# Reordering of the tensor engine's per-head attention work through order strings, with a later row-maximum on the vector engine for short tiles

A Trainium2 kernel in raw Bass, reviewed for correctness before it was run.

## The reference

~~~python
import numpy as np
import jax
import jax.numpy as jnp
def _softmax(x, axis=-1):
    return jax.nn.softmax(x, axis=axis)
def _gelu(x):
    return jax.nn.gelu(x, approximate=True)
def _silu(x):
    return jax.nn.silu(x)
def _sigmoid(x):
    return jax.nn.sigmoid(x)
def _layernorm(x, axis=-1, eps=1e-05):
    m = jnp.mean(x, axis=axis, keepdims=True)
    v = jnp.var(x, axis=axis, keepdims=True)
    return (x - m) / jnp.sqrt(v + eps)
def _scatter_add(tgt, idx, src, axis=0):
    return tgt.at[idx].add(src)
def _segment_sum(src, seg, n):
    return jax.ops.segment_sum(src, seg, n)
kernel_name = 'mk_adaln_d1_jaxref_r4_19d30b'
def setup_inputs(seed: int=0):
    np.random.seed(seed)
    _w = jnp.asarray
    def _L0_attn_setup():
        import jax, jax.numpy as jnp
        import numpy as np
        import math
        N_HEAD = 16
        HEAD_QKV = 256
        WM_DECAY_LENGTH = 512
        WM_DECAY_RATE = 1.0
        WM_ECHOIC = 16
        def decay_weight_matrix(n):
            dl = WM_DECAY_LENGTH - WM_ECHOIC + 1
            nums = jnp.linspace(0.0, 1.0, dl)
            decay_values = 1.0 - jnp.power(nums, 1.0 / (np.e * WM_DECAY_RATE))
            decay_values = jnp.concatenate([jnp.ones(WM_ECHOIC - 1), decay_values])
            decay_values = decay_values[:n]
            idx = jnp.arange(n)[:, None] - jnp.arange(n)[None, :]
            mat = decay_values[jnp.clip(idx, 0, n - 1)]
            return jnp.tril(mat).astype(jnp.float32)
        key = jax.random.key(seed)
        k1, k2, k3 = jax.random.split(key, 3)
        B, T, C = (2, 512, 256)
        x = jax.random.normal(k1, (B, T, C), dtype=jnp.float32)
        W_attn = jax.random.normal(k2, (C, 3 * HEAD_QKV), dtype=jnp.float32) * (1.0 / math.sqrt(C))
        W_proj = jax.random.normal(k3, (HEAD_QKV, C), dtype=jnp.float32) * (1.0 / math.sqrt(HEAD_QKV))
        return {'x': x, 'W_attn': W_attn, 'W_proj': W_proj}
    _L0_attn_in = _L0_attn_setup()
    def _L0_ffn_setup():
        import jax, jax.numpy as jnp
        import numpy as np
        ALPHA = 1.0
        key = jax.random.key(seed)
        ks = jax.random.split(key, 7)
        B, S, IN, OUT = (8, 2048, 256, 256)
        RANK, DDIM, UDIM = (4, 100, 50)
        return {'hidden_states': jax.random.normal(ks[0], (B, S, IN), dtype=jnp.float32), 'W': jax.random.normal(ks[1], (OUT, IN), dtype=jnp.float32) * 0.02, 'b': jax.random.normal(ks[2], (OUT,), dtype=jnp.float32) * 0.02, 'lora_down': jax.random.normal(ks[3], (RANK, DDIM), dtype=jnp.float32) * 0.1, 'lora_up': jax.random.normal(ks[4], (UDIM, RANK), dtype=jnp.float32) * 0.1, 'down_aux': jax.random.normal(ks[5], (DDIM, IN), dtype=jnp.float32) * 0.03, 'up_aux': jax.random.normal(ks[6], (OUT, UDIM), dtype=jnp.float32) * 0.03}
    _L0_ffn_in = _L0_ffn_setup()
    _L0_c = _w((lambda *s: np.random.randn(*s).astype(np.float32) * 0.05)(1, 256))
    _L0_wmod = _w((lambda *s: np.random.randn(*s).astype(np.float32) * 0.05)(256, 6 * 256) * 256 ** (-0.5))
    _d = {'L0_attn_x': _L0_attn_in['x'], 'L0_attn_W_attn': _L0_attn_in['W_attn'], 'L0_attn_W_proj': _L0_attn_in['W_proj'], 'L0_ffn_W': _L0_ffn_in['W'], 'L0_ffn_b': _L0_ffn_in['b'], 'L0_ffn_lora_down': _L0_ffn_in['lora_down'], 'L0_ffn_lora_up': _L0_ffn_in['lora_up'], 'L0_ffn_down_aux': _L0_ffn_in['down_aux'], 'L0_ffn_up_aux': _L0_ffn_in['up_aux'], 'L0_c': _L0_c, 'L0_wmod': _L0_wmod}
    _x0 = _d['L0_attn_x']
    _d['L0_attn_x'] = jax.random.normal(jax.random.fold_in(jax.random.key(seed), 1), (1, 4096, 256), dtype=_x0.dtype)
    del _x0
    return _d
def reference(L0_attn_x, L0_attn_W_attn, L0_attn_W_proj, L0_ffn_W, L0_ffn_b, L0_ffn_lora_down, L0_ffn_lora_up, L0_ffn_down_aux, L0_ffn_up_aux, L0_c, L0_wmod):
    def _L0_attn_ref(x, W_attn, W_proj):
        import jax, jax.numpy as jnp
        import numpy as np
        import math
        N_HEAD = 16
        HEAD_QKV = 256
        WM_DECAY_LENGTH = 512
        WM_DECAY_RATE = 1.0
        WM_ECHOIC = 16
        def decay_weight_matrix(n):
            dl = WM_DECAY_LENGTH - WM_ECHOIC + 1
            nums = jnp.linspace(0.0, 1.0, dl)
            decay_values = 1.0 - jnp.power(nums, 1.0 / (np.e * WM_DECAY_RATE))
            decay_values = jnp.concatenate([jnp.ones(WM_ECHOIC - 1), decay_values])
            decay_values = decay_values[:n]
            idx = jnp.arange(n)[:, None] - jnp.arange(n)[None, :]
            mat = decay_values[jnp.clip(idx, 0, n - 1)]
            return jnp.tril(mat).astype(jnp.float32)
        B, T, C = x.shape
        hd = HEAD_QKV // N_HEAD
        qkv = x @ W_attn
        q, k, v = jnp.split(qkv, 3, axis=-1)
        q = q.reshape(B, T, N_HEAD, hd).transpose(0, 2, 1, 3)
        k = k.reshape(B, T, N_HEAD, hd).transpose(0, 2, 1, 3)
        v = v.reshape(B, T, N_HEAD, hd).transpose(0, 2, 1, 3)
        att = jnp.einsum('bhqd,bhkd->bhqk', q, k) * (1.0 / math.sqrt(hd))
        causal = jnp.tril(jnp.ones((T, T), dtype=bool))
        att = jnp.where(causal, att, -jnp.inf)
        att = jax.nn.softmax(att, axis=-1)
        att = att * decay_weight_matrix(T)
        y = jnp.einsum('bhqk,bhkd->bhqd', att, v)
        y = y.transpose(0, 2, 1, 3).reshape(B, T, HEAD_QKV)
        return y @ W_proj
    def _L0_ffn_ref(hidden_states, W, b, lora_down, lora_up, down_aux, up_aux):
        import jax, jax.numpy as jnp
        import numpy as np
        ALPHA = 1.0
        lilora_weight = up_aux @ (lora_up @ (lora_down @ down_aux))
        base = jnp.einsum('bsi,oi->bso', hidden_states, W) + b
        delta = jnp.einsum('bsi,oi->bso', hidden_states, lilora_weight)
        return base + ALPHA * delta
    x = L0_attn_x
    mod = (_silu(L0_c) @ L0_wmod).reshape(L0_c.shape[0], 6, 1, -1)
    sa, ca, ga, sb, cb, gb = (mod[:, 0], mod[:, 1], mod[:, 2], mod[:, 3], mod[:, 4], mod[:, 5])
    ga = (2 * (ga >= 0) - 1) * jnp.maximum(jnp.abs(ga), 0.25)
    gb = (2 * (gb >= 0) - 1) * jnp.maximum(jnp.abs(gb), 0.25)
    h = _layernorm(x, axis=-1) * (1 + ca) + sa
    x = x + ga * _L0_attn_ref(h, L0_attn_W_attn, L0_attn_W_proj)
    h = _layernorm(x, axis=-1) * (1 + cb) + sb
    x = x + gb * _L0_ffn_ref(h, L0_ffn_W, L0_ffn_b, L0_ffn_lora_down, L0_ffn_lora_up, L0_ffn_down_aux, L0_ffn_up_aux)
    return x
_drawn_inputs = setup_inputs
def setup_inputs(seed=0):
    import zlib
    import numpy as np
    out = dict(_drawn_inputs(seed))
    spreads = {}
    factors = {'L0_attn_W_attn': 4.512,
     'L0_attn_W_proj': 4.462,
     'L0_ffn_b': 200.0,
     'L0_ffn_lora_down': 8.0,
     'L0_ffn_lora_up': 8.0,
     'L0_ffn_down_aux': 8.0,
     'L0_ffn_up_aux': 8.0,
     'L0_ffn_W': 8.0}
    for name, (base, spread) in spreads.items():
        noise = np.random.default_rng([zlib.crc32(name.encode()), seed]).standard_normal(out[name].shape)
        drawn = base * np.exp(spread * noise) if base else spread * noise
        out[name] = jnp.asarray(drawn.astype(out[name].dtype))
    for name, factor in factors.items():
        out[name] = (out[name] * factor).astype(out[name].dtype)
    return out
~~~

## The kernel before

This version passed the check below.

Parts that the change does not touch are left out, as marked.

~~~python
import concourse.bass as bass
from concourse import mybir
from contextlib import ExitStack
def kernel_body(nc, x, w_attn, w_proj, ffn_wT, ffn_b, lora_downT, lora_upT, down_aux, up_auxT,
                            cond_cols, w_mod, ident_in, causal_in, decay_cols, out):
    fp32 = mybir.dt.float32
    bf16 = mybir.dt.bfloat16
    ALU = mybir.AluOpType
    ACT = mybir.ActivationFunctionType
    AX_X = mybir.AxisListType.X
    P = 128
    T, C = x.shape
    CH = C // P
    NT = T // P
    NH, HD = 16, 16
    PARTS = 3
    PAIRS = [(0, 0), (0, 1), (0, 2), (1, 0), (1, 1), (2, 0)]
    SROWS = len(PAIRS) * HD
    G = 4
    GT = G * P
    NG = NT // G
    EPS = 1e-5
    BANK = 512
    CW = 2 * BANK
    RING = 3
    WIN = 5
    VR = 8
    SCORE_SCALE = -0.25
    SUM_LIMIT = 1e37
    def chunks(i):
        return -(-(i + 1) * P // CW)
    def chunk_keys(i, c):
        n = (i + 1) * P
        return max(0, n - CW * (c + 1)), n - CW * c
    def blocks(i):
        return min(WIN, i + 1)
    def jobs(i):
        nb = blocks(i)
        return [(0, min(3, nb))] + ([(3, nb)] if nb > 3 else [])
    NCMAX = chunks(NT - 1)
    first_multi = min(i for i in range(NT) if chunks(i) > 1)
    chunk_base = [0]
    for i in range(NT):
        chunk_base.append(chunk_base[-1] + NH * chunks(i))
    older_base = [0]
    for i in range(NT):
        older_base.append(older_base[-1] + NH * (chunks(i) - 1))
    jobs_base = [0]
    for i in range(NT):
        jobs_base.append(jobs_base[-1] + len(jobs(i)) * NH)
    class Unit:
        def __init__(self, i, q, s):
            self.i, self.q, self.s = i, q, s
            self.h = q * 3 + s
            self.nc = chunks(i)
            self.buf = (i * NH + s) % RING
            self.jobs = jobs(i)
        def chunk(self, c):
            return self.h * self.nc + (chunk_base[self.i] + c)
        def units(self):
            return self.h + self.i * NH
        def older(self, c):
            return self.h * (self.nc - 1) + (older_base[self.i] + c - 1)
        def place(self, c):
            if self.nc <= 2:
                return (self.i * NH + self.s - c) % RING
            return 0 if c == 0 else 1 + (c - 1) % 2
        def place_free(self, c):
            prev = self.back(1)
            if self.nc == 1:
                n = self.chunk(0) - (RING - 1)
                return None if isinstance(n, int) and n <= 0 else n
            if self.nc == 2:
                return prev.chunk(0) + c
            if c == 0:
                return prev.chunk(0) + 1
            if c <= 2:
                last = max(range(1, prev.nc), key=lambda k: (prev.nc > 2 and k % 2 == c % 2, k))
                return prev.chunk(last) + 1
            return self.chunk(c - 2) + 1
        def slot(self):
            return (self.s - 1) % 3
        def groups_before_reuse(self):
            if isinstance(self.h, int) and self.h < 2:
                return self.i * GROUPS
            return self.q + (self.i * GROUPS + 1 + (self.s - 1) // 3)
        def groups_issued(self):
            if isinstance(self.h, int) and self.h < 2:
                return self.i * GROUPS + self.h
            return self.q + (self.i * GROUPS + (self.s + 2) // 3)
        def all_jobs(self):
            return self.h * len(self.jobs) + jobs_base[self.i]
        def back(self, lag):
            if isinstance(self.q, int):
                h = self.h - lag
                i = self.i
                if h < 0:
                    h, i = h + NH, i - 1
                return Unit(i, h // 3, h % 3) if i >= 0 else None
            s = self.s - lag
            return Unit(self.i, self.q + s // 3, s % 3)
    PEEL = 4
    def tile_units(eng, i, body):
        for h in range(PEEL):
            body(Unit(i, h // 3, h % 3), h)
        with eng.Fori(0, (NH - PEEL) // 3) as k:
            for r in range(3):
                s = PEEL + r
                body(Unit(i, k + s // 3, s % 3), None)
    TLAG = 2
    GROUPS = 1 + (NH - 1) // 3
    def paired(eng, n, body):
        for g in (0, 1):
            body(g, g, 0, g, n - 1 - g)
        with eng.Fori(1, n // 2 - 1) as k:
            for b in range(2):
                body(k * 2 + b, b, k, 2, 2)
        for g in (n - 2, n - 1):
            body(g, g % 2, g // 2, 2, n - 1 - g)
    parts_d = nc.dram_tensor("parts_d", [PARTS, 2, C, T], bf16, kind="Internal").ap()
    v_d = nc.dram_tensor("v_d", [T, C], fp32, kind="Internal").ap()
    y_d = nc.dram_tensor("y_d", [T, C], fp32, kind="Internal").ap()
# ... lines 123 to 127 left out
    with ctx:
        def sb(name, shape, dt, scope=ctx):
            return scope.enter_context(nc.sbuf_tensor(name, shape, dt))
        def sem(name):
            return ctx.enter_context(nc.semaphore(name))
# ... lines 133 to 166 left out
        with s1:
# ... lines 168 to 200 left out
            pt_ps = s1.enter_context(nc.psum_tensor("pt_ps", [P, CH, GT], fp32))
            kq_ps = s1.enter_context(nc.psum_tensor("kq_ps", [P, 4, GT], fp32))
            v_ps = s1.enter_context(nc.psum_tensor("v_ps", [P, G, C], fp32))
            w_ps = kq_ps
            KQ_OFF = [C, C + P, 0, P]
            SHIFT_A, SCALE_A, SHIFT_B, SCALE_B = range(4)
            MOD_OF = [0, 1, 3, 4]
# ... lines 208 to 212 left out
            def _(sp):
# ... lines 214 to 225 left out
                def body(g, b, k, first, last):
                    tok = bass.ds(g * GT, GT)
                    if last >= 2:
                        sp.wait_ge(xn_ready, g + 1)
                        load_x(g + 2, b)
                    for n, ready in ((0, high_ready), (None, v_out), (1, mid_ready), (2, low_ready)):
                        sp.wait_ge(ready, g + 1)
                        if n is None:
                            sp.dma_start(v_tiles[:, bass.ds(g * G, G), :], v_sb).then_inc(v_stored[b], 16)
                            continue
# ... lines 236 to 242 left out
                for g in range(NG):
                    body(g, g % 2, g // 2, min(g, 2), min(NG - 1 - g, 2))
                sp.wait_ge(k_loaded, 16 * len(PAIRS) * NG)
                for b in range(2):
                    sp.wait_ge(v_stored[b], 16 * (NG // 2))
# ... lines 248 to 292 left out
            def _(dve):
# ... lines 294 to 306 left out
                for cc in range(CH):
                    n = step(nc.vector.tensor_scalar(sil_bc[:, cc, :], ones_t[:], sil[:, cc:cc + 1], None, ALU.mult))
                assert n == V_SIL
                dve.wait_ge(pe_step, PE_MOD)
# ... lines 311 to 314 left out
                for a, v in ((0, SHIFT_A), (1, SHIFT_B)):
                    for cc in range(CH):
                        n = step(nc.vector.tensor_scalar(sh_bc[:, a, cc, :], ones_t[:], mod_c[:, v, cc:cc + 1], None, ALU.mult))
                assert n == V_SH
                for v in (SCALE_A, SCALE_B):
                    serial(nc.vector.tensor_scalar_add(mod_c[:, v, :], mod_c[:, v, :], 1.0))
                dve.wait_ge(pe_step, PE_BIAS)
                for cc in range(CH):
                    step(nc.vector.tensor_scalar(wa_f[:, cc, 0:C], wa[:, cc, 0:C], mod_c[:, SCALE_A, cc:cc + 1],
                                                 SCORE_SCALE, ALU.mult, ALU.mult))
                    step(nc.vector.tensor_scalar(wa_f[:, cc, C:3 * C], wa[:, cc, C:3 * C],
                                                 mod_c[:, SCALE_A, cc:cc + 1], None, ALU.mult))
                step(nc.vector.tensor_copy(kq_bias[:, 0:2], w_ps[:, 2, 0:2]))
                step(nc.vector.tensor_scalar(kq_bias[:, 2:4], w_ps[:, 2, 2:4], SCORE_SCALE, None, ALU.mult))
                serial(nc.vector.tensor_copy(v_bias[:], w_ps[:, 1, 0:C]))
                assert steps[0] == V_BIAS
# ... lines 331 to 469 left out
        def attention(full):
            tag = "full_" if full else "fast_"
            s2 = ExitStack()
            q_loaded = [sem(tag + f"q_loaded{b}") for b in range(2)]
# ... lines 474 to 493 left out
            with s2:
# ... lines 495 to 501 left out
                TC = 32
# ... lines 503 to 514 left out
                s_ps = s2.enter_context(nc.psum_tensor(tag + "s_ps", [P, RING, CW], fp32))
                t_ps = s2.enter_context(nc.psum_tensor(tag + "t_ps", [P, 2, BANK], fp32))
# ... lines 517 to 519 left out
                def _(sp):
# ... lines 521 to 526 left out
                            sp.wait_ge(head_ready, NH * (2 * m - 2))
                            if older_base[2 * m - 2] > 0:
                                sp.wait_ge(older_ready, older_base[2 * m - 2])
                        for j, (qp, _) in enumerate(PAIRS):
                            sp.dma_start(q_stack[HD * j:HD * (j + 1), m % 2, :, :],
                                         parts_d[qp, 1, :, 2 * P * m:2 * P * (m + 1)].rearrange("(h d) t -> d h t", d=HD)
                                         ).then_inc(q_loaded[m % 2], 16)
                        if m >= VR // 2:
                            sp.wait_ge(staged, GROUPS * (2 * m - VR + WIN + 1))
                        sp.dma_start(vals[:, (2 * m) % VR:(2 * m) % VR + 2, :], v_tiles[:, 2 * m:2 * m + 2, :]
                                     ).then_inc(vals_loaded[m % 2], 16)
                        for i in (2 * m - 4, 2 * m - 3):
                            if i >= 0:
                                store_y(i)
                    for i in range(NT - 4, NT):
                        store_y(i)
                    for b in range(2):
                        sp.wait_ge(y_stored[b], 16 * (NT // 2))
                def score_chunk(pe, u, c):
                    k0, k1 = chunk_keys(u.i, c)
                    b = u.place(c)
                    need = u.place_free(c)
                    if need is not None:
                        pe.wait_ge(exp_done, need)
                    q = q_stack[:, (u.i // 2) % 2, u.h, P * (u.i % 2):P * (u.i % 2 + 1)]
                    for o in range(0, k1 - k0, BANK):
                        n = min(BANK, k1 - k0 - o)
                        diag = c == 0 and k0 + o + n == k1
                        last = nc.tensor.matmul(s_ps[:, b, o:o + n], q, k_stack[:, u.h, k0 + o:k0 + o + n],
                                                start=True, stop=not diag)
                        if diag:
                            last = nc.tensor.matmul(s_ps[:, b, o + n - P:o + n], ident_b[:], causal[:], start=False, stop=True)
                    last.then_inc(head_ready if c == 0 else older_ready, 1)
                def transpose_job(pe, u, j):
                    if j == 0:
                        pe.wait_ge(exp_done, u.chunk(0) + 1)
                    prev = u.back(1)
                    if prev is not None and j < len(prev.jobs):
                        pe.wait_ge(job_out, prev.all_jobs() + (j + 1))
                    if j == 0 and isinstance(u.h, int) and u.h == 1 and u.i > 0:
                        pe.wait_ge(y_out, u.i)
                    if j == 1:
                        pe.wait_ge(group_out, u.groups_issued())
                    w0 = min(CW, (u.i + 1) * P)
                    b0, b1 = u.jobs[j]
                    for b in range(b0, b1):
                        lo = w0 - P * (blocks(u.i) - b)
                        last = nc.tensor.transpose(t_ps[:, j, P * (b - b0):P * (b - b0 + 1)], probs[:, u.buf, lo:lo + P], ident[:])
                    last.then_inc(job_ready, 1)
                def group_heads(u):
                    return [u] if isinstance(u.h, int) and u.h == 0 else [u.back(2), u.back(1), u]
                def values_group(pe, u, b0=0, b1=WIN):
                    n = u.q + u.i * GROUPS
                    if b0 == 0:
                        after = Unit(u.i, u.q, u.s + 1)
                        pe.wait_ge(job_out, after.all_jobs())
                        pe.wait_ge(staged, n + 1)
                        if not (isinstance(n, int) and n == 0):
                            pe.wait_ge(group_out, n)
                    heads = group_heads(u)
                    vs = vstage0 if len(heads) == 1 else vstage
                    nb = blocks(u.i)
                    for b in range(b0, min(b1, nb)):
                        for j, v in enumerate(heads):
                            last = nc.tensor.matmul(g_ps[TC * j:TC * (j + 1), 0:P], vs[:, b, j, :],
                                                    probsT[:, v.slot(), b, :], start=(b == 0), stop=(b == nb - 1))
                    if b1 >= nb:
                        last.then_inc(group_done, 1)
                def turn_back(pe, i):
                    last_t = Unit(i + 1, 0, 0) if i + 1 < NT else Unit(i, (NH - 1) // 3, (NH - 1) % 3)
                    pe.wait_ge(job_out, last_t.all_jobs() + 1)
                    pe.wait_ge(group_out, GROUPS * (i + 1))
                    for g in range(GROUPS):
                        w = TC if g == 0 else 3 * TC
                        o = 0 if g == 0 else TC + 3 * TC * (g - 1)
                        last = nc.tensor.transpose(t_ps[:, 0, o:o + w], yT_sb[0:w, g, :], ident[0:w, 0:w])
                    last.then_inc(back_ready, 1)
                @block.tensor
                def _(pe):
                    def body(u, peeled):
                        t = u.back(TLAG)
                        if peeled == 0 and u.i % 2 == 0:
                            pe.wait_ge(q_loaded[(u.i // 2) % 2], 96 * (u.i // 4 + 1))
                        prev = u.back(1)
                        older = list(range(1, prev.nc)) if prev is not None else []
                        for c in older[0:2]:
                            score_chunk(pe, prev, c)
                        if peeled == 2 and u.i > 0:
                            group = Unit(u.i - 1, (NH - 1) // 3, 0)
                        elif peeled == 3:
                            group = Unit(u.i, 0, 0)
                        else:
                            group = u.back(3) if peeled is None and u.s == 0 else None
                        SPLIT = 2
                        early = group is not None and prev.nc > 2 and blocks(group.i) > SPLIT and peeled != 3
                        if early:
                            values_group(pe, group, 0, SPLIT)
                        score_chunk(pe, u, 0)
                        if early:
                            for c in older[2:]:
                                score_chunk(pe, prev, c)
                            values_group(pe, group, SPLIT)
                        if peeled == 3 and u.i > 0:
                            turn_back(pe, u.i - 1)
                        if group is not None and not early:
                            values_group(pe, group)
                        if t is not None:
                            transpose_job(pe, t, 0)
                        if not early:
                            for c in older[2:]:
                                score_chunk(pe, prev, c)
                        if t is not None and len(t.jobs) > 1:
                            transpose_job(pe, t, 1)
                    for i in range(NT):
                        tile_units(pe, i, body)
                    for c in range(1, NCMAX):
                        score_chunk(pe, Unit(NT - 1, (NH - 1) // 3, (NH - 1) % 3), c)
                    for h in (NH - 2, NH - 1):
                        for j in range(2):
                            transpose_job(pe, Unit(NT - 1, h // 3, h % 3), j)
                    values_group(pe, Unit(NT - 1, (NH - 1) // 3, 0))
                    turn_back(pe, NT - 1)
                    if not full:
                        pe.wait_ge(t_step, worst_steps)
                        nc.tensor.transpose(t_ps[0:1, 1, 0:P], worst_row[:], ident[:]).then_inc(worst_ready, 1)
                @block.scalar
                def _(act):
                    def exponential(u, c):
                        k0, k1 = chunk_keys(u.i, c)
                        b = u.place(c)
                        if full:
                            act.wait_ge(max_ready, u.chunk(c) + 1)
                        elif c == 0:
                            act.wait_ge(max_ready, u.units() + 1)
                        else:
                            act.wait_ge(older_ready, u.older(c) + 1)
                        par = u.i % 2
                        cm = c if full else 0
                        dst = src = s_ps[:, b, 0:k1 - k0]
                        if c == 0:
                            old = u.back(RING)
                            if old is not None:
                                act.wait_ge(job_ready, old.all_jobs() + len(old.jobs))
                            dst = probs[:, u.buf, 0:k1 - k0]
                        nc.scalar.activation(dst, src, ACT.Exp, bias=negmax[:, par, u.h, cm:cm + 1], scale=-1.0,
                                             accum_out=sums[:, par, u.h, c:c + 1]).then_inc(exp_done, 1)
                    def weights(i):
                        act.wait_ge(spread_ready, i + 1 - first_multi)
                        n = chunks(i)
                        nc.scalar.activation(weight[:, :, 0:n], spread[:, :, 0:n], ACT.Exp).then_inc(weight_ready, 1)
                    def body(u, peeled):
                        for c in range(u.nc):
                            exponential(u, c)
                        if full and peeled == 0 and u.i > 0 and chunks(u.i - 1) > 1:
                            weights(u.i - 1)
                    for i in range(NT):
                        tile_units(act, i, body)
                    if full:
                        weights(NT - 1)
                @block.gpsimd
                def _(pool):
                    nc.gpsimd.memset(vstage0[:], 0.0).then_inc(zeroed, 1)
                    nc.gpsimd.memset(vstage[:], 0.0).then_inc(zeroed, 1)
                    pool.wait_ge(zeroed, 2)
                    def stage(i, q, heads):
                        nb = blocks(i)
                        kt = i + 1 - nb
                        vs, h = (vstage0, 0) if heads == 1 else (vstage, q * 3 + 1)
                        done = 0
                        while done < nb:
                            r = (kt + done) % VR
                            n = min(nb - done, VR - r)
                            src = vals[:, r:r + n, bass.ds(h * HD, heads * HD)].rearrange("p b (j d) -> p b j d", d=HD)
                            last = nc.gpsimd.tensor_copy(vs[:, done:done + n, :, 0:HD], src)
                            done += n
                        last.then_inc(staged, 1)
                    def last_group(i):
                        pool.wait_ge(group_done, GROUPS * i + GROUPS - 1)
                        stage(i, GROUPS - 2, 3)
                    def body(u, peeled):
                        if peeled == 0 and u.i > 0:
                            last_group(u.i - 1)
                        if peeled == 1:
                            if u.i % 2 == 0:
                                pool.wait_ge(vals_loaded[(u.i // 2) % 2], 16 * (u.i // 4 + 1))
                            stage(u.i, 0, 1)
                        if peeled is None and u.s == 1:
                            k = u.q - 1
                            pool.wait_ge(group_done, k + (GROUPS * u.i + 1))
                            stage(u.i, k, 3)
                    for i in range(NT):
                        tile_units(pool, i, body)
                    last_group(NT - 1)
                tsteps = [0]
                @block.vector
                def _(dve):
                    dve.wait_ge(decay_loaded, 16)
                    def serial(ins):
                        tsteps[0] += 1
                        ins.then_inc(t_step, 1)
                        dve.wait_ge(t_step, tsteps[0])
                    def evacuate(u, j):
                        if u is None or j >= len(u.jobs):
                            return
                        if j == 0:
                            need = u.groups_before_reuse()
                            if not isinstance(need, int) or need > 0:
                                dve.wait_ge(group_done, need)
                        dve.wait_ge(job_ready, u.all_jobs() + (j + 1))
                        b0, b1 = u.jobs[j]
                        src = t_ps[:, j, 0:P * (b1 - b0)].rearrange("p (b q) -> p b q", q=P)
                        d0 = WIN - blocks(u.i) + b0
                        nc.vector.tensor_tensor(probsT[:, u.slot(), b0:b1, :], src, dec_c[:, d0:d0 + b1 - b0, :],
                                                ALU.mult).then_inc(job_out, 1)
                    def maximum(u, c):
                        k0, k1 = chunk_keys(u.i, c)
                        b = u.place(c)
                        if c == 0:
                            dve.wait_ge(head_ready, u.units() + 1)
                        else:
                            dve.wait_ge(older_ready, u.older(c) + 1)
                        lo = 0 if full else max(0, k1 - k0 - P * WIN)
                        nc.vector.tensor_reduce(out=negmax[:, u.i % 2, u.h, c:c + 1], in_=s_ps[:, b, lo:k1 - k0],
                                                axis=AX_X, op=ALU.min).then_inc(max_ready, 1)
                    if not full:
                        serial(nc.vector.memset(worst[:], 0.0))
                    def spreads(i):
                        n = chunks(i)
                        dve.wait_ge(max_ready, chunk_base[i + 1])
                        if i > first_multi:
                            dve.wait_ge(weight_ready, i - first_multi)
                        serial(nc.vector.tensor_reduce(out=negtop[:], in_=negmax[:, i % 2, :, 0:n], axis=AX_X, op=ALU.min))
                        nc.vector.tensor_tensor(spread[:, :, 0:n], negtop[:].unsqueeze(2).to_broadcast([P, NH, n]),
                                                negmax[:, i % 2, :, 0:n], ALU.subtract).then_inc(spread_ready, 1)
                    def factors(i):
                        n = chunks(i)
                        dve.wait_ge(exp_done, chunk_base[i + 1])
                        if not full:
                            serial(nc.vector.reduce_sum(total[:], sums[:, i % 2, :, 0:n], axis=AX_X))
                            serial(nc.vector.tensor_tensor(worst[:], worst[:], total[:], ALU.max))
                            serial(nc.vector.reciprocal(factor[:], total[:]))
                            return
                        if n == 1:
                            serial(nc.vector.reciprocal(factor[:], sums[:, i % 2, :, 0]))
                            return
                        dve.wait_ge(weight_ready, i + 1 - first_multi)
                        serial(nc.vector.tensor_tensor(scaled[:, :, 0:n], weight[:, :, 0:n], sums[:, i % 2, :, 0:n], ALU.mult))
                        serial(nc.vector.reduce_sum(total[:], scaled[:, :, 0:n], axis=AX_X))
                        serial(nc.vector.reciprocal(total[:], total[:]))
                        serial(nc.vector.tensor_tensor(factor[:], total[:], weight[:, :, 0], ALU.mult))
                    def finish(i):
                        dve.wait_ge(back_ready, i + 1)
                        if i >= 2:
                            dve.wait_ge(y_stored[i % 2], 16 * (i // 2))
                        nc.vector.tensor_tensor(y_sb[:, i % 2, :].rearrange("p (h d) -> p h d", d=HD),
                                                t_ps[:, 0, :].rearrange("p (h w) -> p h w", w=TC)[:, :, 0:HD],
                                                factor[:].unsqueeze(2).to_broadcast([P, NH, HD]), ALU.mult).then_inc(y_out, 1)
                    def group_to_sb(u):
                        n = u.q + u.i * GROUPS
                        dve.wait_ge(group_done, n + 1)
                        if u.i > 0 and isinstance(u.h, int) and u.h == 0:
                            dve.wait_ge(back_ready, u.i)
                        w = TC * len(group_heads(u))
                        nc.vector.tensor_copy(yT_sb[0:w, u.q, :], g_ps[0:w, 0:P]).then_inc(group_out, 1)
                    def body(u, peeled):
                        t = u.back(TLAG)
                        prev = u.back(1)
                        older = list(range(1, prev.nc)) if full and prev is not None else []
                        for c in older[0:1]:
                            maximum(prev, c)
                        if not full:
                            maximum(u, 0)
                        if peeled == 2 and u.i > 0:
                            group_to_sb(Unit(u.i - 1, (NH - 1) // 3, 0))
                        if peeled == 3:
                            if u.i > 0:
                                finish(u.i - 1)
                            group_to_sb(Unit(u.i, 0, 0))
                        if peeled is None and u.s == 0:
                            group_to_sb(u.back(3))
                        evacuate(t, 0)
                        for c in older[1:2]:
                            maximum(prev, c)
                        evacuate(t, 1)
                        for c in older[2:]:
                            maximum(prev, c)
                        if full:
                            maximum(u, 0)
                        if u.i > 0:
                            if full and peeled == 0 and chunks(u.i - 1) > 1:
                                spreads(u.i - 1)
                            if peeled == 1:
                                factors(u.i - 1)
                    for i in range(NT):
                        tile_units(dve, i, body)
                    end = Unit(NT - 1, NH // 3, NH % 3)
                    for c in range(1, NCMAX if full else 1):
                        maximum(end.back(1), c)
                    for lag in range(TLAG, 0, -1):
                        for j in range(2):
                            evacuate(end.back(lag), j)
                    group_to_sb(Unit(NT - 1, (NH - 1) // 3, 0))
                    if full:
                        spreads(NT - 1)
                    factors(NT - 1)
                    finish(NT - 1)
                    if not full:
                        serial(nc.vector.tensor_reduce(out=worst_row[:], in_=worst[:], axis=AX_X, op=ALU.max))
                        nc.vector.wait_ge(worst_ready, 1)
                        serial(nc.vector.tensor_reduce(out=worst_row[0:1, :], in_=t_ps[0:1, 1, 0:P], axis=AX_X, op=ALU.max))
                        serial(nc.vector.tensor_scalar(redo[:], worst_row[0:1, :], SUM_LIMIT, None, ALU.is_gt))
        attention(False)
        again = nc.values_load(redo[0:1, 0:1], min_val=0, max_val=1)
        with nc.If(again > 0):
            attention(True)
        B3 = 2
        NB = NT // B3
        xy_loaded = [sem(f"xy_loaded{b}") for b in range(2)]
        yT_ready = sem("yT_ready")
        yT_out = sem("yT_out")
        att_ready = sem("att_ready")
        x2_done = sem("x2_done")
        var_ready = sem("var_ready")
        dev_ready = sem("dev_ready")
        n_ready = sem("n_ready")
        nT_ready = sem("nT_ready")
        nT_out = sem("nT_out")
        ff_ready = sem("ff_ready")
        biased = sem("biased")
        o_ready = sem("o_ready")
        o_stored = [sem(f"o_stored{b}") for b in range(2)]
        r_step = sem("r_step")
        s3 = ExitStack()
        with s3:
            x_sb = sb("x_sb", [P, 2, B3, C], fp32, s3)
            yy = sb("yy", [P, 2, B3, C], fp32, s3)
            yT = sb("yT", [P, 2, B3, CH, P], fp32, s3)
            x2 = sb("x2", [P, 2, B3, C], fp32, s3)
            x2b = sb("x2b", [P, 2, B3, C], fp32, s3)
            nrm = sb("nrm", [P, 2, B3, C], fp32, s3)
            nT = sb("nT", [P, 2, B3, CH, P], fp32, s3)
            o_sb = sb("o_sb", [P, 2, B3, C], fp32, s3)
            q6 = sb("q6", [P, B3, 6], fp32, s3)
            mv3 = sb("mv3", [P, 2, B3, 2], fp32, s3)
            sd3 = sb("sd3", [P, 2, B3], fp32, s3)
            rs3 = sb("rs3", [P, 2, B3], fp32, s3)
            yT_ps = s3.enter_context(nc.psum_tensor("yT_ps", [P, 2, B3, CH, P], fp32))
            at_ps = s3.enter_context(nc.psum_tensor("at_ps", [P, 2, B3, C], fp32))
            nT_ps = s3.enter_context(nc.psum_tensor("nT_ps", [P, 2, B3, CH, P], fp32))
            ff_ps = s3.enter_context(nc.psum_tensor("ff_ps", [P, 2, B3, C], fp32))
            block = s3.enter_context(nc.Block())
            @block.sync
            def _(sp):
                def load(m):
                    sp.dma_start(yy[:, m % 2], y_tiles[:, B3 * m:B3 * (m + 1), :]).then_inc(xy_loaded[m % 2], 16)
                    sp.dma_start(x_sb[:, m % 2], x_tiles[:, B3 * m:B3 * (m + 1), :]).then_inc(xy_loaded[m % 2], 16)
                load(0)
                load(1)
                for m in range(NB):
                    if m + 2 < NB:
                        sp.wait_ge(x2_done, m + 1)
                        load(m + 2)
                    sp.wait_ge(o_ready, m + 1)
                    sp.dma_start(out_tiles[:, B3 * m:B3 * (m + 1), :], o_sb[:, m % 2]).then_inc(o_stored[m % 2], 16)
                for b in range(2):
                    sp.wait_ge(o_stored[b], 16 * (NB // 2))
            @block.tensor
            def _(pe):
                def half_a(m):
                    b = m % 2
                    pe.wait_ge(xy_loaded[b], 32 * (m // 2 + 1))
                    if m >= 2:
                        pe.wait_ge(yT_out, m - 1)
                    for t in range(B3):
                        for cc in range(CH):
                            last = nc.tensor.transpose(yT_ps[:, b, t, cc, :], yy[:, b, t, P * cc:P * (cc + 1)], ident[:])
                    last.then_inc(yT_ready, 1)
# ... lines 904 to 1011 left out
def kernel(**inputs):
# ... lines 1013 to 1018 left out
    P, WIN, LENGTH, ECHOIC = 128, 5, 512, 16
    ramp = _np.linspace(0.0, 1.0, LENGTH - ECHOIC + 1).astype(_np.float32)
    decay = 1.0 - _np.power(ramp, _np.float32(1.0 / _np.e))
    decay = _np.concatenate([_np.ones(ECHOIC - 1), decay]).astype(_np.float32)
    dist = _np.arange(P)[:, None] + P * (WIN - 1) - _np.arange(P * WIN)[None, :]
    rows = _np.where((dist >= 0) & (dist < LENGTH), decay[_np.clip(dist, 0, LENGTH - 1)], 0).astype(_np.float32)
    cols = rows.reshape(P, WIN, P).transpose(2, 1, 0)
    bf16 = _mybir.dt.np(_mybir.dt.bfloat16)
    causal = _np.where(_np.arange(P)[None, :] > _np.arange(P)[:, None], 1e30, 0.0).astype(bf16)
    ins = {
        "x": a("L0_attn_x")[0],
        "w_attn": a("L0_attn_W_attn"), "w_proj": a("L0_attn_W_proj"),
        "ffn_wT": a("L0_ffn_W").T, "ffn_b": a("L0_ffn_b")[None, :],
        "lora_downT": a("L0_ffn_lora_down").T, "lora_upT": a("L0_ffn_lora_up").T,
        "down_aux": a("L0_ffn_down_aux"), "up_auxT": a("L0_ffn_up_aux").T,
# ... lines 1034 to 1038 left out
    for name, v in ins.items():
        v = _np.ascontiguousarray(v)
        arrays[f"{name}_dram"] = v
        args.append(nc.dram_tensor(f"{name}_dram", v.shape, _mybir.dt.from_np(v.dtype), kind="ExternalInput").ap())
    out = nc.dram_tensor("out_dram", ins["x"].shape, _mybir.dt.float32, kind="ExternalOutput").ap()
    kernel_body(nc, *args, out)
    r = _run(nc, [arrays], core_ids=[0])
    return r.results[0]["out_dram"][None]
~~~

## The change

The change replaces the fixed sequence of steps in the tensor engine's unit body by short strings, one for each situation: a value group in two parts, a value group in one part, and no group with long or short rows. In units with no value group whose previous unit has at most two chunks, the first transposes of the head two back now go out before the new score chunk. On the vector engine the first-pass maximum of a tile with one or two chunks moves behind the first evacuation, so that transposed probabilities leave PSUM sooner. The aim is to shorten waits between the engines while keeping the same work and the same semaphore counts.

~~~diff
--- before.py
+++ after.py
@@ -19,8 +19,9 @@
     G = 4
     GT = G * P
     NG = NT // G
     EPS = 1e-5
+    PV_E, PV_L, NO_E, NO_L, LAZY = "aSOb01", "SP01", "S0O1", "0S1", 1
     BANK = 512
     CW = 2 * BANK
     RING = 3
     WIN = 5
@@ -618,26 +619,29 @@
                         else:
                             group = u.back(3) if peeled is None and u.s == 0 else None
                         SPLIT = 2
                         early = group is not None and prev.nc > 2 and blocks(group.i) > SPLIT and peeled != 3
-                        if early:
-                            values_group(pe, group, 0, SPLIT)
-                        score_chunk(pe, u, 0)
-                        if early:
-                            for c in older[2:]:
-                                score_chunk(pe, prev, c)
-                            values_group(pe, group, SPLIT)
+                        order = (PV_E if early else PV_L) if group is not None else (NO_E if prev is not None and prev.nc > 2 else NO_L)
                         if peeled == 3 and u.i > 0:
-                            turn_back(pe, u.i - 1)
-                        if group is not None and not early:
-                            values_group(pe, group)
-                        if t is not None:
-                            transpose_job(pe, t, 0)
-                        if not early:
-                            for c in older[2:]:
-                                score_chunk(pe, prev, c)
-                        if t is not None and len(t.jobs) > 1:
-                            transpose_job(pe, t, 1)
+                            order = order[:order.index("S") + 1] + "B" + order[order.index("S") + 1:]
+                        for o in order:
+                            if o == "a":
+                                values_group(pe, group, 0, SPLIT)
+                            if o == "b":
+                                values_group(pe, group, SPLIT)
+                            if o == "P":
+                                values_group(pe, group)
+                            if o == "S":
+                                score_chunk(pe, u, 0)
+                            if o == "O":
+                                for c in older[2:]:
+                                    score_chunk(pe, prev, c)
+                            if o == "B":
+                                turn_back(pe, u.i - 1)
+                            if o == "0" and t is not None:
+                                transpose_job(pe, t, 0)
+                            if o == "1" and t is not None and len(t.jobs) > 1:
+                                transpose_job(pe, t, 1)
                     for i in range(NT):
                         tile_units(pe, i, body)
                     for c in range(1, NCMAX):
                         score_chunk(pe, Unit(NT - 1, (NH - 1) // 3, (NH - 1) % 3), c)
@@ -790,12 +794,13 @@
                         nc.vector.tensor_copy(yT_sb[0:w, u.q, :], g_ps[0:w, 0:P]).then_inc(group_out, 1)
                     def body(u, peeled):
                         t = u.back(TLAG)
                         prev = u.back(1)
+                        lazy = u.nc <= 2 and LAZY
                         older = list(range(1, prev.nc)) if full and prev is not None else []
                         for c in older[0:1]:
                             maximum(prev, c)
-                        if not full:
+                        if not full and not lazy:
                             maximum(u, 0)
                         if peeled == 2 and u.i > 0:
                             group_to_sb(Unit(u.i - 1, (NH - 1) // 3, 0))
                         if peeled == 3:
@@ -804,8 +809,10 @@
                             group_to_sb(Unit(u.i, 0, 0))
                         if peeled is None and u.s == 0:
                             group_to_sb(u.back(3))
                         evacuate(t, 0)
+                        if not full and lazy:
+                            maximum(u, 0)
                         for c in older[1:2]:
                             maximum(prev, c)
                         evacuate(t, 1)
                         for c in older[2:]:
~~~

## The check

The check is the build for the chip, then a run in the instruction-level simulator with its race detector on. The run must end, and the outputs must be finite and agree with the reference within bounds. The ways it can end:

A. it passes
B. a data race: two accesses to the same memory (SBUF, PSUM or DRAM) that nothing orders, a PSUM bank conflict among them
C. a semaphore race: a wait that different increments can meet, or an increment or clear that is not ordered with a wait and can change what the wait sees
D. deadlock or hang: instructions wait on each other for ever, whether the build finds the cycle, the simulator stops, or the run times out
E. NaN or inf turns up in an output or on the way
F. wrong values: finite, but they differ from the reference by more than the check allows
G. a read of memory that was never written or still holds another tile's data, or an access out of bounds
H. the build refuses the kernel: no space, an operand or instruction that the hardware rules do not allow, or a check of the builder such as low-precision accumulation
I. the chip stops the program with an error

## The review, before the run

The riskiest point is whether each order string still issues every step that the old code issued. The rest is whether the moved steps keep their waits satisfiable.

**Coverage of older chunks.** `older = list(range(1, prev.nc))`. Chunks 1 and 2 are scored at the top of the body, and `older[2:]` is scored only by letter "O". That list is `[3]` exactly when `prev.nc == 4`. With T = 4096, NT = 32, and `chunks(24)` = ceil(3200/1024) = 4, so this covers tiles 24 to 31.

The old code scored `older[2:]` in both branches: under `if early:`, and after `transpose_job(pe, t, 0)` under `if not early:`. The new strings give:
- PV_E "aSOb01" and NO_E "S0O1" contain O.
- NO_L "0S1" has no O, but it is used only when `prev.nc <= 2` or there is no previous unit, so nothing is lost.
- PV_L "SP01" has no O. It is used whenever `group` exists and `early` is false.

`early` carries `and peeled != 3`. At `peeled == 3`, `group = Unit(u.i, 0, 0)` always exists, so every tile takes PV_L there and, for `u.i > 0`, the string becomes "SBP01". For tile 24, `prev` is head 2 with four chunks, so chunk 3 of head 2 is never scored. The other group units of that tile are early (`prev.nc` 4, `blocks` 5), so they keep O.

**Semaphore count at tile 24.**
- `older_base[24]` = 8·16 + 8·32 = 384. Head 2, chunk 3 has `older(3)` = 2·3 + 384 + 2 = 392.
- ACT in `exponential` waits for `older_ready` ≥ 393. PE has given 384 + 6 (heads 0 and 1) + 2 (head 2, chunks 1 and 2) = 392.
- The next `older_ready` increment would be head 3, chunk 1, at the first unit of the `Fori`. `place_free(1)` picks `last` = 3 of head 2 and waits for `exp_done` ≥ 780 (`chunk_base[24]` = 768, plus 8 + 3 + 1).
- ACT has done 779 exponentials and is stopped on the missing chunk.

PE waits for ACT and ACT waits for PE. DVE then stops at the next `head_ready`, and SP stops on later `head_ready`/`older_ready` waits. The fast pass always runs, so the input data cannot avoid this.

**Moved steps before tile 24.**
- "0S1": `transpose_job(t, 0)` needs `exp_done` for head u−2 and `job_out` for head u−3. Neither depends on S(u), so putting it first is safe.
- Lazy maximum: DVE does `evacuate(t, 0)`, then `maximum(u, 0)`, then `evacuate(t, 1)`. PE issues 0 and S before 1 in both "0S1" and "SP01", so DVE never waits for something PE holds behind a DVE result. S(u) needs exponentials of earlier units only.
- Boundary at tile 16, head 0: DVE is not lazy and PE uses "0S1". The transpose needs head 13 of tile 15, evacuated one unit earlier, and S needs the exponential of head 15, whose maximum is already done. There is no cycle.
- `s_ps` reuse still goes through `exp_done`, which follows `max_ready`, so the DVE read is ordered before the next PE write.
- `t_ps` bank 0: `turn_back` still waits on `job_out` and `group_out`, and job 0 of head 1 still waits on `y_out`. S, B, P keep their old order.
- Job 1 still waits on `group_out`, and a split group still has no transpose between its parts, so the accumulation bits are not cleared midway.
- Increment order on `head_ready`, `job_ready` and `group_done` is unchanged, each from one engine.
- Shapes, dtypes and allocations are untouched, and "B" always finds an "S".

The least trusted place is `PV_L = "SP01"` at `peeled == 3` for four-chunk tiles. Nothing elsewhere issues the dropped chunk: the tail loop after the tiles scores only the very last head.

A 3%, B 1%, C 1%, D 92%, E 0.5%, F 1%, G 0.5%, H 0.5%, I 0.5%.

Forecast: D.

## The result

The version deadlocked.

~~~text
DeadlockException: Deadlock detected!
simulate(): machine quiescent with 7 timeline(s) still parked — deadlock:
  core 0 I-1122: parked on SemWait { wait: SyncWait { sync_type: semaphore, id: 133, ant_name: Some("fast_head_ready"), wait_mode: sem_ge_imm, wait_value: Some(416), wait_reg: None }, receive_overhead_ns: 0 }
  core 0 I-15401: parked on DeviceAcquire { device: Engine { engine: Activation, component: WAIT_STAGE }, role: OTHER, parts: DeviceParts { mask: 65535, mode: 0 } }
  core 0 I-15401: parked on SemWait { wait: SyncWait { sync_type: semaphore, id: 134, ant_name: Some("fast_older_ready"), wait_mode: sem_ge_imm, wait_value: Some(393), wait_reg: None }, receive_overhead_ns: 8 }
  core 0 I-15403: parked on DeviceAcquire { device: Engine { engine: Activation, component: WAIT_STAGE }, role: OTHER, parts: DeviceParts { mask: 65535, mode: 0 } }
  core 0 I-48026: parked on SemWait { wait: SyncWait { sync_type: semaphore, id: 136, ant_name: Some("fast_exp_done"), wait_mode: sem_ge_reg, wait_value: None, wait_reg: Some("PE_tmp_8715") }, receive_overhead_ns: 12 }
  core 0 I-48800: parked on SemWait { wait: SyncWait { sync_type: semaphore, id: 140, ant_name: Some("fast_group_done"), wait_mode: sem_ge_reg, wait_value: None, wait_reg: Some("Pool_tmp_17754") }, receive_overhead_ns: 8 }
  core 0 I-49046: parked on SemWait { wait: SyncWait { sync_type: semaphore, id: 133, ant_name: Some("fast_head_ready"), wait_mode: sem_ge_reg, wait_value: None, wait_reg: Some("DVE_tmp_21372") }, receive_overhead_ns: 11 }
  Core 0: PE waits for ACT, ACT waits for PE.
  The program has branches, so an instruction said to be still to come may never run.
  Core 0: PE is stuck at I-48026 (FusedRegOps, just before kernel.py:556): fast_exp_done (Sem136) is 779 and must be >= 780. ACT I-15401 (Activation, kernel.py:675) would add 1, but ACT is stuck at it; 212 more instructions would add to it.
  Core 0: ACT is stuck at I-15401 (Activation, kernel.py:675): fast_older_ready (Sem134) is 392 and must be >= 393. PE I-8743 (Matmult, kernel.py:556) would add 1, but comes 4 instructions after I-48026, where PE is stuck; 151 more instructions would add to it.
  Core 0: DVE is stuck at I-49046 (FusedRegOps, just before kernel.py:753): fast_head_ready (Sem133) is 388 and must be >= 389. PE I-8790 (Matmult, kernel.py:559) would add 1, but comes 16 instructions after I-48026, where PE is stuck; 51 more instructions would add to it.
[cut]
~~~

## The repair

A later version passed the same check. Against the failing version:

~~~diff
--- before.py
+++ after.py
@@ -614,19 +614,19 @@
                             score_chunk(pe, prev, c)
                         if peeled == 2 and u.i > 0:
                             group = Unit(u.i - 1, (NH - 1) // 3, 0)
                         elif peeled == 3:
                             group = Unit(u.i, 0, 0)
                         else:
                             group = u.back(3) if peeled is None and u.s == 0 else None
                         SPLIT = 2
                         early = group is not None and prev.nc > 2 and blocks(group.i) > SPLIT and peeled != 3
-                        order = (PV_E if early else PV_L) if group is not None else (NO_E if prev is not None and prev.nc > 2 else NO_L)
+                        order = (PV_E if early else "SP0O1" if prev is not None and prev.nc > 2 else PV_L) if group is not None else (NO_E if prev is not None and prev.nc > 2 else NO_L)
                         if peeled == 3 and u.i > 0:
                             order = order[:order.index("S") + 1] + "B" + order[order.index("S") + 1:]
                         for o in order:
                             if o == "a":
                                 values_group(pe, group, 0, SPLIT)
                             if o == "b":
                                 values_group(pe, group, SPLIT)
                             if o == "P":
                                 values_group(pe, group)
~~~

## Why

**The fault.** Chunks 1 and 2 of the previous head are scored at the top of the tensor engine's body, in `for c in older[0:2]:`. Anything beyond them is scored only under letter "O", in `for c in older[2:]:`. The new constant `PV_L` is "SP01" and has no "O". The line `order = (PV_E if early else PV_L) if group is not None else ...` picks `PV_L` for every unit that has a group and is not early.

`early` contains `and peeled != 3`, and at `peeled == 3` the group is always `Unit(u.i, 0, 0)`. So the fourth unit of every tile runs "SP01", or "SBP01" once "B" is inserted. The old code ran S, B, P, 0, then `older[2:]`, then 1 in that place.

`older[2:]` is non-empty only when `prev.nc` is 4. `chunks(i)` is 1, 2, 3 and 4 for tiles 0–7, 8–15, 16–23 and 24–31. Tile 24 is therefore the first tile to lose a step, and the step lost is chunk 3 of head 2.

**The arithmetic at tile 24.**
- `older_base[24]` = 16·(8·0 + 8·1 + 8·2) = 384.
- PE raises `older_ready` three times each for heads 0 and 1, and twice for head 2. That makes 392.
- ACT, at `exponential` for head 2, chunk 3, waits for `older(3) + 1` = 2·3 + 384 + 2 + 1 = 393. The tool prints 392 against 393.
- `chunk_base[24]` = 768. ACT has finished 768 + 2·4 + 3 = 779 exponentials.

**Who waits for whom.** In PE's code order, the body of head 3 runs without the missing chunk. The first `Fori` unit, head 4, follows. It opens with `score_chunk(pe, prev, c)` for head 3, chunk 1. `place_free(1)` there takes `last` = 3 of head 2 and gives 768 + 8 + 3 + 1 = 780.

In ACT's code order, the exponential of head 2, chunk 3 is the one that would bring `exp_done` to 780. So PE waits for ACT. ACT waits for an `older_ready` increment, and the next one in PE's order comes 4 instructions after PE's own wait. The tool reports exactly this: "fast_exp_done (Sem136) is 779 and must be >= 780".

DVE is a follower. It waits for head 4 of tile 24, 4 + 24·16 + 1 = 389, and finds 388. SP's wait for 416 on `head_ready` is 16·26, also further down PE's order. The value Pool waits for is not printed.

**The repair.** The single changed line uses "SP0O1" when a group exists, the unit is not early and `prev.nc > 2`. With "B" inserted this is S, B, P, 0, O, 1, which is the old order. It changes behaviour only at `peeled == 3` of tiles 24–31, because with `prev.nc` equal to 3 the "O" step is empty. It restores the missing score matmuls and their increments, so it cures the fault and does not merely silence the check.

The later version passed with "0S1", `LAZY`, `PV_E` and `NO_E` left as they were. Those parts of the change did not cause the deadlock.

**Not settled.** Lowering ACT's wait or PE's wait instead would not supply the scores. With PE's wait lowered, ACT would take a later chunk's signal for the missing one (not run). Whether the passing run entered `attention(True)` is not shown; the same body serves that pass.

## On a chip

Yes. The `older_ready` increment is missing from the instruction stream itself, so on a chip PE and ACT would wait on each other until the execute timed out (not run). This rests on the code, and on the Trainium skill, "Debugging Trainium Hangs", which lists an unsatisfiable set of semaphore waits as a cause of a kernel-level hang.

## The review in hindsight

The review named the fault, the letter and the numbers that the tool later printed: 392 against 393, and 779 against 780.

The deciding step was "Coverage of older chunks". It listed the strings without an "O" and asked, for each, under which condition the string is chosen and whether `older[2:]` can be non-empty there. That cleared "0S1", which is reached only with `prev.nc <= 2` or no previous unit. It convicted "SP01", because `early` carries `and peeled != 3` while `group` always exists at that unit.

The review then turned the missing step into counts for one tile and followed PE to the wait in front of its next `older_ready` increment, through `place_free(1)`. This showed a closed cycle rather than a wrong value: the next increment that could release ACT lay behind PE's own wait.

Its clearing of the "0S1" order and the later maximum is borne out by the repaired version, which kept both and passed. No real flaw was found.

## What to carry to other kernels

When branches are replaced by a table or string of steps, list every step of the old code and check that each selected string still contains it under every condition in which that step does work. A step that is empty for most trips, such as `older[2:]` here, hides its loss until the first trip where it is not empty, so find that trip and count the semaphores there. Look closely at flags that exclude one special trip, such as `peeled != 3`, because they send it to the default string. Then follow the producer through the waits ahead of its next increment of that semaphore: if one of them can be met only after the starved consumer moves on, the lost step is a deadlock.
